# A change to a kernel

A Trainium2 kernel in raw Bass. Each change is traced through the code before it is run; then its result is given, and at the end why.

## The inputs

From the reference program:

~~~python
kernel_name = 'mk_xattn_ffn_d1_seqx_r4_30ac66'
~~~

The reference program's inputs, by name, type and shape:

~~~text
x: float32 [16, 512, 256]
ctx_1024: float32 [16, 1601, 256]
L0_xattn_Wq: float32 [256, 256]
L0_xattn_bq: float32 [256]
L0_xattn_Wk: float32 [256, 256]
L0_xattn_bk: float32 [256]
L0_xattn_Wv: float32 [256, 256]
L0_xattn_bv: float32 [256]
L0_xattn_Wo: float32 [256, 256]
L0_xattn_bo: float32 [256]
L0_ffn_Wr: float32 [256, 16]
L0_ffn_Wg: float32 [16, 256, 128]
L0_ffn_Wu: float32 [16, 256, 128]
L0_ffn_Wd: float32 [16, 128, 256]
L0_ffn_Sg: float32 [256, 256]
L0_ffn_Su: float32 [256, 256]
L0_ffn_Sd: float32 [256, 256]
~~~

## The kernel

This version passes the check below. Parts that the changes do not touch are left out, as marked.

~~~python
from contextlib import ExitStack
import concourse.bass as bass
from concourse import mybir
P = 128
F32 = mybir.dt.float32
BF16 = mybir.dt.bfloat16
I32 = mybir.dt.int32
U32 = mybir.dt.uint32
ALU = mybir.AluOpType
ACT = mybir.ActivationFunctionType
AX_X = mybir.AxisListType.X
TOP_K = 32
ROUNDS = TOP_K // 8
LN_EPS = 1e-5
GONE = -3.0e38
TPB = 4
class Count:
    def __init__(self):
        self.base, self.n = 0, 0
    def next(self):
        self.n += 1
        return self.now()
    def now(self, back=0):
        return self.base + (self.n - back)
    def at(self, base):
        self.base, self.n = base, 0
def since(v, first):
    return not isinstance(v, int) or v >= first
def live(v, lag, n):
    return not isinstance(v, int) or 0 <= v - lag < n
def xattn_moe_kernel(nc, x, ctx_1024, Wq, bq, Wk, bk, Wv, bv, Wo, bo, Wr, Wg, Wu, Wd, Sg, Su, Sd, out):
    B, T, D = x.shape
    S = ctx_1024.shape[1]
    E, _, F = Wg.shape
    FS = Sg.shape[1]
    DC = D // P
    FC = FS // P
    NT = B * T // P
    SF = S // P
    SR = S - SF * P
    SC = SF + 1
    SCALE = float(D) ** -0.5
    assert T == TPB * P and D == 2 * P and F == P and FS == 2 * P and B % 2 == 0 and B >= 6 and 0 < SR < P
    EROWS = B * T + P
    MT = 2 * NT + E
    RING = 8
    TURN = 2 * RING
    assert MT % TURN == 0
    GROUPS = [list(range(g, min(g + 4, SC))) for g in range(0, SC, 4)]
    NG = len(GROUPS)
    CHUNKS = [(c, min(c + 512, S)) for c in range(0, S, 512)]
    TK = 2 * ROUNDS
    RK = 19
    PREP_TURNS = DC * NG + 2 * DC + 1
    BATCH_TURNS = TPB * (NG + 1) + PREP_TURNS + DC + 1 + 2 * FC + TPB // 2 + 1
    def rows(c):
        return P if c < SF else SR
    x_t = x.rearrange("b (j p) d -> p (b j) d", p=P)
    out_t = out.rearrange("b (j p) d -> p (b j) d", p=P)
    with ExitStack() as ctx:
        def sb(name, shape, dt=F32):
            return ctx.enter_context(nc.sbuf_tensor(name, shape, dt))
        def psum(name, shape, dt=F32):
            return ctx.enter_context(nc.psum_tensor(name, shape, dt))
        def sem(name):
            return ctx.enter_context(nc.semaphore(name))
        expert_in = nc.dram_tensor("expert_in", [E * EROWS, D], F32, kind="Internal").ap()
        expert_out = nc.dram_tensor("expert_out", [MT * P, D], F32, kind="Internal").ap()
# ... lines 69 to 97 left out
        before = sb("before", [P, P])
        ones = sb("ones", [P, P])
        iotaE = sb("iotaE", [P, E])
        ebase = sb("ebase", [P, E])
# ... lines 102 to 118 left out
        chosen = sb("chosen", [P, TPB, E])
        cum = sb("cum", [P, TPB + 1, E])
        rank = sb("rank", [P, TPB, E])
        onehot = sb("onehot", [P, TPB, 2, E])
# ... lines 123 to 129 left out
        def weight(buf, i, w):
            return buf[:, i, w * DC * D:(w + 1) * DC * D].rearrange("p (c n) -> p c n", c=DC)
# ... lines 132 to 134 left out
        bq_wide, bv_wide = (work[:, 4, (2 + i) * DC * P + D:(3 + i) * DC * P + D].rearrange("p (c n) -> p c n", c=DC)
                            for i in range(2))
        scoreP = psum("scoreP", [P, 2048])
        turnP = [psum(f"turnP{i}", [P, 512]) for i in range(2)]
        pvP = psum("pvP", [P, 512])
        outP = psum("outP", [P, 512])
        SETUP_COPIES = 7
        NWEIGHTS = 16 * 4
        PADS_PLANNED = 3
        TILES_PLANNED = PADS_PLANNED + 3 + 2 * 4 + 9
        PLAN = TILES_PLANNED + 6
# ... lines 146 to 148 left out
        def reuse(of, n):
            at[0] += n
            assert at[0] <= of.shape[1]
            return of[:, at[0] - n:at[0]]
# ... lines 153 to 156 left out
        Wd_sb = reuse(flat_memT, E * D).rearrange("p (e d) -> p e d", e=E)
        passed = reuse(flat_memT, MT * E).rearrange("p (t e) -> p t e", e=E)
        at[0] = 0
        Wgu0_sb = reuse(flat_work, E * 2 * F).rearrange("p (e f) -> p e f", e=E)
        shifted = reuse(flat_work, 2 * NT * E).rearrange("p (t e) -> p t e", e=E)
        count, tiles, incl0, incl1, excl, shift, gap, padf = (reuse(flat_work, E) for _ in range(8))
        lastt, yrow, tidx, trow = (reuse(flat_work, n) for n in (1, 2 * NT, MT, MT))
        at[0] = 0
        gath = reuse(flat_work, 2 * TPB * 2 * D).rearrange("p (r k d) -> p r k d", r=2 * TPB, k=2)
# ... lines 166 to 174 left out
        at[0] = 0
        iota_t = reuse(flat_probT, MT)
        yrow_i = reuse(flat_probT, 2 * NT).bitcast(I32).rearrange("p (t k) -> p t k", k=2)
        tile_row, tile_expert = (reuse(flat_probT, MT).bitcast(I32) for _ in range(2))
        guP = [scoreP[:, 512 * i:512 * i + 512] for i in range(2)]
        ehTP = [scoreP[:, 512 * i:512 * i + 512] for i in range(2, 4)]
        yP = [pvP, outP]
        s_small = sem("small_loaded")
# ... lines 183 to 191 left out
        s_scored = sem("scores_in_psum")
        s_score = sem("scores_copied")
        s_topk = sem("topk_step")
        s_neg = sem("negmax_ready")
        s_exp = sem("exps_done")
        s_masked = sem("prob_masked")
        s_turn = sem("turned")
        s_turnread = sem("turn_read")
        s_pv = sem("pv_done")
        s_att = sem("att_copied")
        s_proj = sem("proj_done")
# ... lines 203 to 214 left out
        s_rexp = sem("route_exp")
        s_cum = sem("cum_step")
        s_scat = [sem(f"rows_scattered{i}") for i in range(2)]
        s_sact = sem("shared_act")
        s_hid = sem("hidden_step")
        s_down = sem("shared_down_copied")
        s_shared = sem("shared_added")
        s_held = {k: sem(f"held_{k}") for k in ("pool", "dve")}
        s_count = sem("counts_summed")
        s_plan = sem("plan_step")
        s_iota = sem("tile_numbers_made")
        s_zero = sem("zero_rows_made")
        s_pad = sem("pad_rows_written")
# ... lines 228 to 243 left out
        PAIR = 2 * TPB
        NP = B // 2
        def walk(eng, step, turn=None):
            for t in range(PAIR):
                step(t, t // TPB, t % TPB, t // TPB % 2)
            if turn:
                first, per = turn.n, 2 * BATCH_TURNS
                assert first % 2 == 0 and per % 2 == 0
            with eng.Fori(1, NP - 1) as p:
                if turn:
                    turn.at(p * per + (first - per))
                for j in range(PAIR):
                    step(p * PAIR + j, p * 2 + j // TPB, j % TPB, j // TPB)
                assert turn is None or turn.n == per
            if turn:
                turn.at((NP - 2) * per + first)
            for t in range(NT - PAIR, NT + 2 * TPB):
                step(t, t // TPB, t % TPB, t // TPB % 2)
        def ewalk(eng, step):
            for i in range(TURN):
                step(i, i)
            with eng.Fori(1, MT // TURN) as p:
                for r in range(TURN):
                    step(p * TURN + r, r)
            for i in range(MT, MT + 6):
                step(i, i % TURN)
        @block.sync
        def _(sp):
            def load_x(b):
                sp.dma_start(res[:, bass.ds(b * TPB, TPB), :], x_t[:, bass.ds(b * TPB, TPB), :]).then_inc(s_x, 16)
            def load_mem(b, par):
                src = ctx_1024[bass.ds(b, 1), :, :]
                sp.dma_start(mem[:, par, 0:SF, 0:D],
                             src[:, 0:SF * P, :].rearrange("a (c p) d -> p (a c) d", p=P)).then_inc(s_mem[par], 16)
                sp.dma_start(mem[0:SR, par, SF, 0:D],
                             src[:, SF * P:S, :].rearrange("a p d -> p (a d)")).then_inc(s_mem[par], 16)
# ... lines 280 to 293 left out
            def load_gate_up(c, done):
                for w, src in enumerate((Wg, Wu)):
                    for e in range(0, E, E // 2):
                        sp.dma_start(Wgu_sb[c][:, e:e + E // 2, w * F:(w + 1) * F],
                                     src[e:e + E // 2, c * P:(c + 1) * P, :].rearrange("e p f -> p e f")).then_inc(done, 16)
            with sp.Fori(1, NP) as p:
                for par in range(2):
                    b = p * 2 + par
                    sp.wait_ge(s_x, b * 16)
                    load_x(b)
                    sp.wait_ge(s_pv, b * TPB - TPB)
                    load_mem(b, par)
            sp.wait_ge(s_scored, NT)
            sp.wait_ge(s_pv, NT)
            load_gate_up(1, s_late)
            load_gate_up(0, s_late)
# ... lines 310 to 319 left out
            def load_rows(i, r):
                row = sp.value_load(tile_row[0:1, bass.ds(i, 1)], min_val=0, max_val=(E - 1) * EROWS + B * T)
                sp.dma_start(xin[:, r, :], expert_in[bass.ds(row, P), :]).then_inc(s_ein[r], 16)
            for i in range(RING):
                load_rows(i, i)
            with sp.Fori(1, MT // RING) as p:
                for r in range(RING):
                    sp.wait_ge(s_eturn, p * RING + (r + 1 - RING))
                    load_rows(p * RING + r, r)
            with sp.Fori(0, NT // TPB) as p:
                sp.wait_ge(s_final, p * (2 * TPB) + 2 * TPB)
                sp.dma_start(out_t[:, bass.ds(p * TPB, TPB), :], res[:, bass.ds(p * TPB, TPB), :]).then_inc(s_out, 16)
            sp.wait_ge(s_out, NT // TPB * 16)
        @block.gpsimd
        def _(pool):
            nc.gpsimd.memset(ident[:], 0.0).then_inc(s_const, 1)
            nc.gpsimd.memset(ones[:], 1.0).then_inc(s_const, 1)
            nc.gpsimd.memset(eps[:], LN_EPS).then_inc(s_const, 1)
            nc.gpsimd.memset(minus_half[:], -0.5).then_inc(s_const, 1)
            nc.gpsimd.memset(cum[:], 0.0).then_inc(s_const, 1)
            nc.gpsimd.memset(mem[:, :, :, D:D + 1], 1.0).then_inc(s_const, 1)
            nc.gpsimd.iota(iotaE[:], pattern=[[1, E]], base=0, channel_multiplier=0,
                           allow_small_or_imprecise_dtypes=True).then_inc(s_const, 1)
            nc.gpsimd.iota(ebase[:], pattern=[[EROWS, E]], base=0, channel_multiplier=0,
                           allow_small_or_imprecise_dtypes=True).then_inc(s_const, 1)
            pool.wait_ge(s_const, 8)
            nc.gpsimd.affine_select(out=ident[:], in_=ident[:], compare_op=ALU.not_equal, fill=1.0, base=0,
                                    pattern=[[-1, P]], channel_multiplier=1).then_inc(s_const, 1)
            nc.gpsimd.affine_select(out=before[:], in_=ones[:], compare_op=ALU.is_ge, fill=0.0, base=-1,
                                    pattern=[[1, P]], channel_multiplier=-1).then_inc(s_const, 1)
            def rstd_of(mv, to, stats_sem, n, done, k):
                pool.wait_ge(stats_sem, n)
                nc.gpsimd.tensor_tensor(to[:], mv[:, :, 1], eps[:], ALU.add).then_inc(done, 1)
                pool.wait_ge(done, k)
                nc.gpsimd.tensor_tensor(to[:], to[:], minus_half[:], ALU.pow).then_inc(done, 1)
            def add_bias(b):
                pool.wait_ge(s_xn, b * TPB + TPB)
                rb = res[:, bass.ds(b * TPB, TPB), :]
                nc.gpsimd.tensor_tensor(rb, rb, out_bias[:, None, :].to_broadcast([P, TPB, D]), ALU.add).then_inc(s_bias, 1)
            rstd_of(meanvar, rstd, s_ln, 2 * TPB, s_lnp, 1)
            pool.wait_ge(s_setup_c, SETUP_COPIES)
            add_bias(0)
            def step(t, b, j, par):
                if live(t, 2, NT):
                    pool.wait_ge(s_exp, t * 2 - 2)
                    nc.gpsimd.tensor_tensor(prob, prob, rest[:, j % 2, :], ALU.subtract).then_inc(s_masked, 1)
                if j == 1 and live(b, -1, B):
                    rstd_of(meanvar, rstd, s_ln, b * 8 + 16, s_lnp, b * 2 + 3)
                if j == 2 and live(b, 2, B):
                    pool.wait_ge(s_route, b * RK - 2 * RK + 15)
                    for n in range(TPB):
                        if n or since(b, 3):
                            pool.wait_ge(s_cum, b * 5 - 10 + n)
                        nc.gpsimd.tensor_tensor(cum[:, n + 1, :], cum[:, n, :], chosen[:, n, :], ALU.add).then_inc(s_cum, 1)
                if j in (1, 2) and live(b, 2, B):
                    h = j - 1
                    n0 = b * 6 - 12 + 3 * h
                    pool.wait_ge(s_sact, b * 2 - 4 + h + 1)
                    nc.gpsimd.tensor_tensor(gateact[:, 0, :], gateact[:, 0, :], gateact[:, 1, :], ALU.mult).then_inc(s_hid, 1)
                    pool.wait_ge(s_hid, n0 + 1)
                    nc.gpsimd.tensor_tensor(gateact[:, 0, :], gateact[:, 0, :], gateact[:, 1, :], ALU.add).then_inc(s_hid, 1)
                    pool.wait_ge(s_hid, n0 + 2)
                    if since(b, 3):
                        pool.wait_ge(s_down, b - 2)
                    nc.gpsimd.tensor_tensor(hid[:, h, :], gateact[:, 0, :], gateact[:, 2, :], ALU.mult).then_inc(s_hid, 1)
                if j == 2 and live(b, -1, B):
                    add_bias(b + 1)
                if j == 3 and live(b, 1, B):
                    rstd_of(meanvar2, rstd2, s_ln2, b * 8, s_ln2p, b * 2 - 1)
                if j == 3 and live(b, 2, B):
                    pool.wait_ge(s_cum, b * 5 - 10 + TPB)
                    pool.wait_ge(s_rankc, b - 1)
                    pool.sem_inc(s_held["pool"], 1)
                    nc.gpsimd.tensor_copy(cum[:, 0, :], cum[:, TPB, :]).then_inc(s_cum, 1)
                    pool.wait_ge(s_route, b * RK - RK)
                    pool.sem_inc(s_held["pool"], 1)
                    for n in range(TPB):
                        for k in range(2):
                            nc.gpsimd.indirect_dma_start(
                                out=expert_in[:, :], out_offset=bass.IndirectOffsetOnAxis(ap=slot_i[:, par, n, k:k + 1], axis=0),
                                in_=xn2[:, par, n, :], in_offset=None).then_inc(s_scat[par], 16)
                    pool.wait_ge(s_down, b - 1)
                    rb = res[:, bass.ds(b * TPB - 2 * TPB, TPB), :]
                    nc.gpsimd.tensor_tensor(rb, rb, down[:], ALU.add).then_inc(s_shared, 1)
            walk(pool, step)
            pool.wait_ge(s_pv, NT)
            nc.gpsimd.iota(iota_t, pattern=[[1, MT]], base=0, channel_multiplier=0,
                           allow_small_or_imprecise_dtypes=True).then_inc(s_iota, 1)
            for r in range(RING):
                pool.wait_ge(s_ystore[r], MT // RING * 16)
            with pool.Fori(0, NT // (2 * TPB)) as p:
                for h in range(2):
                    pool.wait_ge(s_gidx, p * 2 + h + 1)
                    pool.sem_inc(s_held["pool"], 1)
                    for r in range(TPB):
                        for k in range(2):
                            nc.gpsimd.indirect_dma_start(
                                out=gath[:, h * TPB + r, k, :], out_offset=None, in_=expert_out[:, :],
                                in_offset=bass.IndirectOffsetOnAxis(ap=gidx[:, h, r, k:k + 1], axis=0)).then_inc(s_gath[h * TPB + r], 16)
        @block.scalar
        def _(act):
            turn = Count()
            def take():
                act.wait_ge(s_turn, turn.next())
                return turnP[(turn.n - 1) % 2]
            def signal(to):
                act.wait_ge(s_turnread, turn.now())
                act.sem_inc(to, 1)
            act.wait_ge(s_bcol, 1)
            nc.scalar.activation(bcols[:].rearrange("p n c -> p (n c)"), outP[:, 0:3 * DC], ACT.Copy).then_inc(s_bcol, 1)
            act.wait_ge(s_setup_p, 1)
            nc.scalar.activation(WoT_sb, turnP[0][:].rearrange("p (c n) -> p c n", c=DC), ACT.Copy).then_inc(s_setup_c, 1)
            act.wait_ge(s_setup_p, 2)
            nc.scalar.activation(Aqk[:], turnP[1][:].rearrange("p (c n) -> p c n", c=DC), ACT.Copy).then_inc(s_setup_c, 1)
            act.wait_ge(s_setup_p, 3)
            nc.scalar.activation(a_bias[:], pvP[:, 0:DC], ACT.Copy, scale=SCALE).then_inc(s_setup_c, 1)
            nc.scalar.activation(w_rowc[:], pvP[:, 8:8 + DC], ACT.Copy).then_inc(s_setup_c, 1)
            nc.scalar.activation(rowc0[:], pvP[:, 16:17], ACT.Copy, scale=SCALE).then_inc(s_setup_c, 1)
            act.wait_ge(s_setup_p, 4)
            nc.scalar.activation(Cvo[:], turnP[0][:].rearrange("p (c n) -> p c n", c=DC), ACT.Copy).then_inc(s_setup_c, 1)
            act.wait_ge(s_setup_p, 5)
            nc.scalar.activation(out_bias[:], outP[:, 0:D], ACT.Copy).then_inc(s_setup_c, 1)
            def copy_memT(h, q):
                for g in GROUPS:
                    w = sum(rows(c) for c in g)
                    src = take()
                    nc.scalar.activation(memT[:, q, h, g[0] * P:g[0] * P + w], src[:, 0:w], ACT.Copy).then_inc(s_turnread, 1)
            def copy_xnT():
                for c in range(DC):
                    src = take()
                    nc.scalar.activation(xnT[:, c, :], src[:], ACT.Copy).then_inc(s_turnread, 1)
            def copy_qT(b, q):
                for c in range(DC):
                    src = take()
                    nc.scalar.activation(qT[:, c, :], src[:], ACT.Identity, scale=SCALE,
                                         bias=a_bias[:, c:c + 1]).then_inc(s_turnread, 1)
                src = take()
                nc.scalar.activation(rowc[:], src[:, 0:TPB], ACT.Identity, scale=SCALE, bias=rowc0[:, 0:1]).then_inc(s_turnread, 1)
            act.wait_ge(s_setup_c, SETUP_COPIES)
            for h in range(DC):
# ... lines 460 to 462 left out
            def step(t, b, j, par):
# ... lines 464 to 466 left out
                if live(t, 0, NT):
                    if j == 0:
                        act.wait_ge(s_turnread, turn.now())
                    act.wait_ge(s_scored, t + 1)
                    if since(t, 2):
                        act.wait_ge(s_topk, t * TK - 2 * TK + 2)
                        act.wait_ge(s_exp, t * 2 - 3)
                    nc.scalar.activation(score[:, j % 2, :], scoreP[:, 0:S], ACT.Identity,
                                         bias=rowc[:, j:j + 1]).then_inc(s_score, 1)
                if live(t, 3, NT):
                    src = take()
                    if since(t, 4):
                        act.wait_ge(s_proj, t - 3)
                    nc.scalar.activation(attT[:], src[:, 0:D].rearrange("p (c n) -> p c n", c=DC), ACT.Copy).then_inc(s_turnread, 1)
                if j == 0 and live(b, 2, B):
                    for c in range(DC):
                        src = take()
                        nc.scalar.activation(xn2T[:, c, :], src[:], ACT.Copy).then_inc(s_turnread, 1)
                    src = take()
                    nc.scalar.activation(logit[:], src[:, 0:TPB * E].rearrange("p (j e) -> p j e", e=E),
                                         ACT.Copy).then_inc(s_turnread, 1)
                    signal(s_logit)
                if live(t, 2, NT):
                    for g in GROUPS:
                        src = take()
                        if g[0] == 0 and since(t, 3):
                            act.wait_ge(s_pv, t - 2)
                        r = rows(g[-1])
                        nc.scalar.activation(probT[0:r, g[0]:g[-1] + 1, :],
                                             src[0:r, 0:len(g) * P].rearrange("p (c n) -> p c n", n=P),
                                             ACT.Copy).then_inc(s_turnread, 1)
                if j == 2 and live(b, 2, B):
                    src = take()
                    nc.scalar.activation(rank[:], src[:, 0:TPB * E].rearrange("p (j e) -> p j e", e=E),
                                         ACT.Copy).then_inc(s_turnread, 1)
                    signal(s_rankc)
                if live(t, 1, NT):
# ... lines 504 to 511 left out
                if live(t, 2, NT):
                    act.wait_ge(s_pv, t - 1)
                    if since(t, 4):
                        act.wait_ge(s_proj, t - 3)
                        act.wait_ge(s_rsum, t - 3)
                    nc.scalar.activation(att[:, j % 2, :], pvP[:, 0:D + 1], ACT.Copy).then_inc(s_att, 1)
                if j in (0, 1) and live(b, 2, B):
# ... lines 519 to 524 left out
                    nc.scalar.activation(gateact[:, 0, :], src[:], ACT.Tanh, scale=0.5)
                    nc.scalar.activation(gateact[:, 1, :], src[:], ACT.Copy).then_inc(s_turnread, 1)
                    src = take()
                    nc.scalar.activation(gateact[:, 2, :], src[:], ACT.Copy, scale=0.5).then_inc(s_turnread, 1)
                    signal(s_sact)
                if j in (2, 3) and live(b, -1, B):
# ... lines 531 to 535 left out
                if j == 2 and live(b, 2, B):
                    for n in range(0, TPB, 2):
# ... lines 538 to 540 left out
                        nc.scalar.activation(down[:, n:n + 2, :], src[:].rearrange("p (c n) -> p c n", c=2),
                                             ACT.Copy).then_inc(s_turnread, 1)
                    signal(s_down)
            walk(act, step, turn)
            def estep(i, r):
                if live(i, 2, MT):
                    q = r % 2
                    act.wait_ge(s_gu, i - 1)
                    if since(i, 4):
                        act.wait_ge(s_eh, i * 2 - 6)
                    nc.scalar.activation(etanh[:, q, :], guP[q][:, 0:F], ACT.Tanh, scale=0.5).then_inc(s_eact, 1)
                if live(i, 0, MT):
                    act.wait_ge(s_eturn, i + 1)
                    nc.scalar.activation(xinT[:, r % 2], turnP[r % 2][:, 0:D].rearrange("p (c n) -> p c n", c=DC),
                                         ACT.Copy).then_inc(s_eturnc, 1)
                if live(i, 5, MT):
                    q = (r - 5) % RING
                    act.wait_ge(s_y, i - 4)
                    act.dma_start(expert_out[bass.ds(i * P - 5 * P, P), :], yout[:, q % (RING // 2), :]).then_inc(s_ystore[q], 16)
                if live(i, 4, MT):
                    q = (r - 4) % RING
                    act.wait_ge(s_ydone, i - 3)
# ... lines 563 to 568 left out
        def _(dve):
            def stats1(b):
                dve.wait_ge(s_x, b * 16 + 16)
                if since(b, 1):
                    dve.wait_ge(s_xn, b * TPB)
                dve.sem_inc(s_held["dve"], 1)
                for n in range(TPB):
                    nc.vector.bn_stats(stats[:, n, :], res[:, b * TPB + n, :]).then_inc(s_ln, 1)
                dve.wait_ge(s_ln, b * 8 + TPB)
                dve.sem_inc(s_held["dve"], 1)
                for n in range(TPB):
                    nc.vector.bn_aggr(meanvar[:, n, :], stats[:, n, :]).then_inc(s_ln, 1)
            def normed1(b):
                dve.wait_ge(s_lnp, b * 2 + 2)
                if since(b, 1):
                    dve.wait_ge(s_scored, b * TPB - TPB + 1)
                for n in range(TPB):
                    nc.vector.tensor_scalar(xn[:, n, :], res[:, b * TPB + n, :], meanvar[:, n, 0:1], rstd[:, n:n + 1],
                                            ALU.subtract, ALU.mult).then_inc(s_xn, 1)
            dve.wait_ge(s_const, 10)
            dve.wait_ge(s_bcol, 2)
            for c in range(DC):
                nc.vector.tensor_scalar(bq_wide[:, c, :], ones[:], bcols[:, 0, c:c + 1], None, ALU.mult).then_inc(s_wide, 1)
                nc.vector.tensor_scalar(bv_wide[:, c, :], ones[:], bcols[:, 2, c:c + 1], None, ALU.mult).then_inc(s_wide, 1)
            stats1(0)
            normed1(0)
            def step(t, b, j, par):
# ... lines 596 to 654 left out
                    for n in range(TPB):
                        nc.vector.max(rtop[:, n, :], rexp[:, n, :]).then_inc(s_route, 1)
                    dve.wait_ge(s_route, r0 + 7)
                    dve.sem_inc(s_held["dve"], 1)
                    for n in range(TPB):
                        nc.vector.max_index(ridx[:, n, :], rtop[:, n, :], rexp[:, n, :]).then_inc(s_route, 1)
                    nc.vector.tensor_tensor(gates[:, mt, :], rtop[:, :, 0:2], rinv[:, :, None].to_broadcast([P, TPB, 2]),
                                            ALU.mult).then_inc(s_route, 1)
                    dve.wait_ge(s_route, r0 + 12)
                    nc.vector.tensor_copy(choice[:, mt, :], ridx[:, :, 0:2]).then_inc(s_route, 1)
                    dve.wait_ge(s_route, r0 + 13)
                    nc.vector.tensor_tensor(onehot[:], iotaE[:, None, None, :].to_broadcast([P, TPB, 2, E]),
                                            choice[:, mt, :, None].to_broadcast([P, TPB, 2, E]), ALU.is_equal).then_inc(s_route, 1)
                    dve.wait_ge(s_route, r0 + 14)
                    if since(b, 3):
                        dve.wait_ge(s_rankc, b - 2)
                    nc.vector.tensor_tensor(chosen[:], onehot[:, :, 0, :], onehot[:, :, 1, :], ALU.add).then_inc(s_route, 1)
                if live(t, 0, NT):
                    q, k0 = j % 2, t * TK
                    dve.wait_ge(s_score, t + 1)
                    if since(t, 2):
                        dve.wait_ge(s_exp, t * 2 - 2)
                        dve.wait_ge(s_masked, t - 1)
                    dve.sem_inc(s_held["dve"], 1)
                    nc.vector.max(best[:, q, 0:8], score[:, q, :]).then_inc(s_topk, 1)
                    dve.wait_ge(s_topk, k0 + 1)
                    nc.vector.tensor_scalar(negmax[:, q:q + 1], best[:, q, 0:1], -1.0, None, ALU.mult).then_inc(s_neg, 1)
                    nc.vector.match_replace(rest[:, q, :], best[:, q, 0:8], score[:, q, :], GONE).then_inc(s_topk, 1)
                    between()
                    for n in range(1, ROUNDS):
                        b8 = best[:, q, 8 * n:8 * n + 8]
                        dve.wait_ge(s_topk, k0 + 2 * n)
                        dve.sem_inc(s_held["dve"], 1)
                        nc.vector.max(b8, rest[:, q, :]).then_inc(s_topk, 1)
                        dve.wait_ge(s_topk, k0 + 2 * n + 1)
                        dve.sem_inc(s_held["dve"], 1)
                        nc.vector.match_replace(rest[:, q, :], b8, rest[:, q, :], GONE).then_inc(s_topk, 1)
                else:
                    between()
            walk(dve, step)
            done = Count()
            def then(ins):
                ins.then_inc(s_plan, 1)
                dve.wait_ge(s_plan, done.next())
            dve.wait_ge(s_count, 1)
            dve.wait_ge(s_iota, 1)
            nc.vector.memset(zero_rows, 0.0).then_inc(s_zero, 1)
            then(nc.vector.tensor_copy(count, turnP[0][:, 0:E]))
            then(nc.vector.tensor_tensor(padf, count, ebase[:], ALU.add))
            then(nc.vector.tensor_copy(pad_row[:], padf))
            assert done.n == PADS_PLANNED
            then(nc.vector.tensor_scalar(tiles_i[:], count, 1.0 / P, (P - 1.0) / P - 0.5 + 0.5 / P, ALU.mult, ALU.add))
            then(nc.vector.tensor_copy(tiles, tiles_i[:]))
            then(nc.vector.tensor_copy(incl[0], tiles))
            n, a = 1, 0
            while n < E:
                then(nc.vector.tensor_copy(incl[1 - a][:, 0:n], incl[a][:, 0:n]))
                then(nc.vector.tensor_tensor(incl[1 - a][:, n:E], incl[a][:, n:E], incl[a][:, 0:E - n], ALU.add))
                n, a = 2 * n, 1 - a
            upto = incl[a]
            then(nc.vector.tensor_scalar(lastt, upto[:, E - 1:E], -1.0, None, ALU.add))
            then(nc.vector.tensor_scalar(tidx, iota_t, lastt, None, ALU.min))
            then(nc.vector.tensor_tensor(passed, tidx[:, :, None].to_broadcast([P, MT, E]),
                                         upto[:, None, :].to_broadcast([P, MT, E]), ALU.is_ge))
            then(nc.vector.tensor_reduce(trow, passed, AX_X, ALU.add))
            then(nc.vector.tensor_copy(tile_expert, trow))
            then(nc.vector.tensor_scalar(gap, tiles, -float(P), float(EROWS), ALU.mult, ALU.add))
            then(nc.vector.tensor_tensor(passed, passed, gap[:, None, :].to_broadcast([P, MT, E]), ALU.mult))
            then(nc.vector.tensor_reduce(trow, passed, AX_X, ALU.add))
            then(nc.vector.scalar_tensor_tensor(out=tile_row, in0=tidx, scalar=float(P), in1=trow, op0=ALU.mult, op1=ALU.add))
            assert done.n == TILES_PLANNED
            then(nc.vector.tensor_tensor(excl, upto, tiles, ALU.subtract))
            then(nc.vector.scalar_tensor_tensor(out=shift, in0=excl, scalar=float(P), in1=ebase[:], op0=ALU.mult, op1=ALU.subtract))
            then(nc.vector.tensor_tensor(shifted, iotaE[:, None, :].to_broadcast([P, 2 * NT, E]),
                                         choice[:].rearrange("p t k -> p (t k)")[:, :, None].to_broadcast([P, 2 * NT, E]),
                                         ALU.is_equal))
            then(nc.vector.tensor_tensor(shifted, shifted, shift[:, None, :].to_broadcast([P, 2 * NT, E]), ALU.mult))
            then(nc.vector.tensor_reduce(yrow, shifted, AX_X, ALU.add))
            then(nc.vector.tensor_tensor(yrow_i.rearrange("p t k -> p (t k)"), yrow,
                                         slot[:].rearrange("p t k -> p (t k)"), ALU.add))
            assert done.n == PLAN
            def estep(i, r):
                if live(i, 2, MT):
                    q = r % 2
                    g, u = guP[q][:, 0:F], guP[q][:, F:2 * F]
                    dve.wait_ge(s_eact, i - 1)
                    if since(i, 4):
                        dve.wait_ge(s_ehT, i - 3)
                    nc.vector.scalar_tensor_tensor(out=ehid[:, q, :], in0=etanh[:, q, :], scalar=1.0, in1=g,
                                                   op0=ALU.add, op1=ALU.mult).then_inc(s_eh, 1)
                    dve.wait_ge(s_eh, i * 2 - 3)
                    nc.vector.scalar_tensor_tensor(out=ehid[:, q, :], in0=ehid[:, q, :], scalar=0.5, in1=u,
                                                   op0=ALU.mult, op1=ALU.mult).then_inc(s_eh, 1)
                if live(i, 3, MT):
                    q = (r - 3) % 2
                    dve.wait_ge(s_ehT, i - 2)
                    if since(i, 5):
                        dve.wait_ge(s_ydone, i - 4)
                    nc.vector.tensor_copy(ehidT[:, q, :], ehTP[q][:, 0:P]).then_inc(s_ehTc, 1)
            ewalk(dve, estep)
            dve.wait_ge(s_shared, B)
            def indices(p, h):
                nc.vector.tensor_copy(gidx[:, h, :, :], yrow_i[:, bass.ds(p * 2 * TPB + h * TPB, TPB), :]).then_inc(s_gidx, 1)
            def add_up(p, h):
                for r in range(TPB):
                    tile = p * 2 * TPB + h * TPB + r
                    rr = res[:, tile, :]
                    dve.wait_ge(s_gath[h * TPB + r], p * 32 + 32)
                    for k in range(2):
                        if k:
                            dve.wait_ge(s_final, tile * 2 + 1)
                        nc.vector.scalar_tensor_tensor(out=rr, in0=gath[:, h * TPB + r, k, :], scalar=gates[:, tile, k:k + 1], in1=rr,
                                                       op0=ALU.mult, op1=ALU.add).then_inc(s_final, 1)
                dve.wait_ge(s_final, p * (4 * TPB) + (h + 1) * 2 * TPB)
# ... lines 769 to 778 left out
        def _(pe):
# ... lines 780 to 782 left out
            for oc in range(DC):
                for c in range(DC):
                    mm = pe.transpose(turnP[0][:, oc * D + c * P:oc * D + (c + 1) * P], Wo_sb[:, c, oc * P:(oc + 1) * P], ident[:])
            mm.then_inc(s_setup_p, 1)
            def product(to, terms):
                for n, (lhsT, rhs) in enumerate(terms):
                    mm = pe.matmul(to, lhsT, rhs, start=(n == 0), stop=(n == len(terms) - 1))
                return mm
            for c in range(DC):
                mm = product(turnP[1][:, c * D:(c + 1) * D], [(Wq_sb[:, o, c * P:(c + 1) * P], Wk_sb[:, o, :]) for o in range(DC)])
            mm.then_inc(s_setup_p, 1)
            pe.wait_ge(s_bcol, 2)
            pe.wait_ge(s_wide, 2 * DC)
            for c in range(DC):
                product(pvP[:, c:c + 1], [(Wk_sb[:, o, c * P:(c + 1) * P], bcols[:, 0, o:o + 1]) for o in range(DC)])
                product(pvP[:, 8 + c:9 + c], [(Wq_sb[:, o, c * P:(c + 1) * P], bcols[:, 1, o:o + 1]) for o in range(DC)])
            product(pvP[:, 16:17], [(bq_wide[:, o, :], bcols[:, 1, o:o + 1]) for o in range(DC)]).then_inc(s_setup_p, 1)
            pe.wait_ge(s_setup_c, 1)
            for c in range(DC):
                mm = product(turnP[0][:, c * D:(c + 1) * D], [(Wv_sb[:, o, c * P:(c + 1) * P], WoT_sb[:, o, :]) for o in range(DC)])
            mm.then_inc(s_setup_p, 1)
            product(outP[:, 0:D], [(bv_wide[:, o, :], WoT_sb[:, o, :]) for o in range(DC)]
                    + [(ones[0:1, :], bo_row[0:1, :])]).then_inc(s_setup_p, 1)
            pe.wait_ge(s_setup_c, SETUP_COPIES)
            turn = Count()
            def give():
                n = turn.next()
                if not isinstance(n, int) or n > 2:
                    pe.wait_ge(s_turnread, turn.now(2))
                return turnP[(turn.n - 1) % 2]
            def turn_mem(b, h, q):
                if h == 0:
                    pe.wait_ge(s_mem[q], (b - q) * 16 + 32)
                for g in GROUPS:
                    to = give()
                    for n, c in enumerate(g):
                        mm = pe.transpose(to[:, n * P:n * P + rows(c)], mem[0:rows(c), q, c, h * P:(h + 1) * P],
                                          ident[0:rows(c), 0:rows(c)])
                    mm.then_inc(s_turn, 1)
            def turn_xn(src, ready, n0):
                pe.wait_ge(ready, n0)
                for c in range(DC):
                    to = give()
                    for n in range(TPB):
                        mm = pe.transpose(to[:, n * P:(n + 1) * P], src(n, c), ident[:])
                    mm.then_inc(s_turn, 1)
            def query(b):
                pe.wait_ge(s_turnread, turn.now())
                for c in range(DC):
                    product(give()[:], [(Aqk[:, k, c * P:(c + 1) * P], xnT[:, k, :]) for k in range(DC)]).then_inc(s_turn, 1)
                to = give()
                for n in range(TPB):
                    mm = product(to[:, n:n + 1], [(xnT[:, k, n * P:(n + 1) * P], w_rowc[:, k:k + 1]) for k in range(DC)])
                mm.then_inc(s_turn, 1)
            def xn_part(n, c):
                return xn[:, n, c * P:(c + 1) * P]
            for h in range(DC):
                turn_mem(0, h, 0)
            turn_xn(xn_part, s_xn, TPB)
            query(0)
            def step(t, b, j, par):
                if live(t, 0, NT):
                    if j == 0:
                        pe.wait_ge(s_turnread, turn.now())
                    if since(t, 1):
                        pe.wait_ge(s_score, t)
                    for a, z in CHUNKS:
                        mm = product(scoreP[:, a:z], [(qT[:, k, j * P:(j + 1) * P], memT[:, par, k, a:z]) for k in range(DC)])
                    mm.then_inc(s_scored, 1)
                if live(t, 3, NT):
                    pe.wait_ge(s_att, t - 2)
                    to = give()
                    attT_copied = turn.now()
                    for c in range(DC):
                        mm = pe.transpose(to[:, c * P:(c + 1) * P], att[:, (j - 3) % 2, c * P:(c + 1) * P], ident[:])
                    mm.then_inc(s_turn, 1)
                if j == 0 and live(b, 2, B):
                    turn_xn(lambda n, c: xn2[:, par, n, c * P:(c + 1) * P], s_xn2, b * TPB - TPB)
                    pe.wait_ge(s_turnread, turn.now())
                    if isinstance(b, int) and b == 2 or not isinstance(b, int):
                        pe.wait_ge(s_weights, NWEIGHTS)
                    to = give()
                    for n in range(TPB):
                        mm = product(to[:, n * E:(n + 1) * E], [(xn2T[:, k, n * P:(n + 1) * P], Wr_sb[:, k, :]) for k in range(DC)])
                    mm.then_inc(s_turn, 1)
                def turn_prob(g):
                    to = give()
                    for n, c in enumerate(g):
                        mm = pe.transpose(to[0:rows(c), n * P:(n + 1) * P], prob[:, c * P:c * P + rows(c)], ident[:])
                    mm.then_inc(s_turn, 1)
                    return turn.now()
                copied = []
                if live(t, 2, NT):
                    pe.wait_ge(s_masked, t - 1)
                    copied = [turn_prob(g) for g in GROUPS[:2]]
                if live(t, 3, NT):
                    pe.wait_ge(s_turnread, attT_copied)
                    if since(t, 4):
                        pe.wait_ge(s_res, t - 3)
                    product(outP[:, 0:D], [(attT[:, k, :], Cvo[:, k, :]) for k in range(DC)]).then_inc(s_proj, 1)
                if live(t, 2, NT):
                    mq = par if j >= 2 else (par + 1) % 2
                    if since(t, 3):
                        pe.wait_ge(s_att, t - 2)
                    for i, g in enumerate(GROUPS):
                        pe.wait_ge(s_turnread, copied[i])
                        for c in g:
                            mm = pe.matmul(pvP[:, 0:D + 1], probT[0:rows(c), c, :], mem[0:rows(c), mq, c, :],
                                           start=(c == 0), stop=(c == SC - 1))
                        if i + 2 < NG:
                            copied.append(turn_prob(GROUPS[i + 2]))
                    mm.then_inc(s_pv, 1)
                if j == 2 and live(b, 2, B):
                    pe.wait_ge(s_route, b * RK - 2 * RK + 15)
                    pe.wait_ge(s_cum, b * 5 - 10 + TPB)
                    product(give()[:, 0:TPB * E],
                            [(before[:], chosen[:].rearrange("p j e -> p (j e)")),
                             (ones[:], cum[:, 0:TPB, :].rearrange("p j e -> p (j e)"))]).then_inc(s_turn, 1)
                if j in (0, 1) and live(b, 2, B):
                    for w in range(2):
                        f = w * FS + j * P
                        product(give()[:], [(Sgu_sb[:, k, f:f + P], xn2T[:, k, :]) for k in range(DC)]).then_inc(s_turn, 1)
                if j in (2, 3) and live(b, -1, B):
                    turn_mem(b + 1, j - 2, (par + 1) % 2)
                if j == 2 and live(b, -1, B):
                    turn_xn(xn_part, s_xn, b * TPB + 2 * TPB)
                if j == 3 and live(b, -1, B):
                    query(b + 1)
                if j == 2 and live(b, 2, B):
                    pe.wait_ge(s_hid, b * 6 - 6)
                    for n in range(0, TPB, 2):
                        to = give()
                        for m in range(2):
                            mm = product(to[:, m * D:(m + 1) * D],
                                         [(hid[:, f, (n + m) * P:(n + m + 1) * P], Sd_sb[:, f, :]) for f in range(FC)])
                        mm.then_inc(s_turn, 1)
            walk(pe, step, turn)
            pe.wait_ge(s_cum, 5 * B)
            pe.wait_ge(s_turnread, turn.now())
            product(turnP[0][:, 0:E], [(ones[:], cum[:, 0, :])]).then_inc(s_count, 1)
            pe.wait_ge(s_plan, TILES_PLANNED)
            pe.wait_ge(s_res, NT)
            pe.wait_ge(s_late, 144)
            expert = {}
            def know(i, r, lag):
                if live(i, lag, MT) and r - lag not in expert:
                    expert[r - lag] = pe.value_load(tile_expert[0:1, bass.ds(i - lag, 1)], min_val=0, max_val=E - 1)
            def estep(i, r):
                if r == 0:
                    expert.clear()
                    know(i, r, 2)
                    know(i, r, 4)
                if live(i, 2, MT):
                    q = r % 2
                    e_gu = expert[r - 2]
                    pe.wait_ge(s_eturnc, i - 1)
                    if since(i, 4):
                        pe.wait_ge(s_eh, i * 2 - 6)
                    product(guP[q][:, 0:2 * F], [(xinT[:, q, k, :], Wgu_sb[k][:, bass.ds(e_gu, 1), :]) for k in range(DC)]).then_inc(s_gu, 1)
                if r < TURN - 1:
                    know(i + 1, r + 1, 2)
                    know(i + 1, r + 1, 4)
                if live(i, 0, MT):
                    pe.wait_ge(s_ein[r % RING], (i - r % RING) * 2 + 16)
                    if since(i, 2):
                        pe.wait_ge(s_eturnc, i - 1)
                    for c in range(DC):
                        mm = pe.transpose(turnP[r % 2][:, c * P:(c + 1) * P], xin[:, r % RING, c * P:(c + 1) * P], ident[:])
                    mm.then_inc(s_eturn, 1)
                if live(i, 4, MT):
                    q = r % 2
                    pe.wait_ge(s_ehTc, i - 3)
                    if since(i, 6):
                        pe.wait_ge(s_y, i - 5)
                    product(yP[q][:, 0:D], [(ehidT[:, q, :], Wd_sb[:, bass.ds(expert[r - 4], 1), :])]).then_inc(s_ydone, 1)
                if live(i, 3, MT):
                    q = (r - 3) % 2
                    pe.wait_ge(s_eh, i * 2 - 4)
                    if since(i, 5):
                        pe.wait_ge(s_ehTc, i - 4)
                    pe.transpose(ehTP[q][:, 0:P], ehid[:, q, :], ident[:]).then_inc(s_ehT, 1)
            ewalk(pe, estep)
_INS = ["x", "ctx_1024", "L0_xattn_Wq", "L0_xattn_bq", "L0_xattn_Wk", "L0_xattn_bk", "L0_xattn_Wv", "L0_xattn_bv",
        "L0_xattn_Wo", "L0_xattn_bo", "L0_ffn_Wr", "L0_ffn_Wg", "L0_ffn_Wu", "L0_ffn_Wd", "L0_ffn_Sg", "L0_ffn_Su", "L0_ffn_Sd"]
def kernel(**inputs):
# ... lines 968 to 973 left out
    for name in _INS:
        a = _np.ascontiguousarray(inputs[name])
        arrays[f"in_{name}_dram"] = a
        args.append(nc.dram_tensor(f"in_{name}_dram", a.shape, _mybir.dt.from_np(a.dtype), kind="ExternalInput").ap())
    shape = _np.shape(inputs["x"])
    args.append(nc.dram_tensor("out_0_dram", shape, _mybir.dt.float32, kind="ExternalOutput").ap())
# ... lines 980 to 983 left out
~~~

## The check

Each version is built for the chip and then run in the instruction-level simulator with its race detector on. The run must end, and the outputs must be finite and agree with the reference within bounds. A version can fail by a data race, a semaphore race, a deadlock, NaN or inf, wrong values, a read of memory that it has not written, or a refusal by the build. The simulator fills memory that was never written with NaN and refuses most reads of bytes that still belong to an earlier tile.

## Change 1, to the kernel above

~~~diff
--- before.py
+++ after.py
@@ -363,6 +363,10 @@
                 if live(t, 2, NT):
                     pool.wait_ge(s_exp, t * 2 - 2)
                     nc.gpsimd.tensor_tensor(prob, prob, rest[:, j % 2, :], ALU.subtract).then_inc(s_masked, 1)
+                if isinstance(b, int) and b == B + 1 and j == 0:
+                    pool.wait_ge(s_pv, NT)
+                    nc.gpsimd.iota(iota_t, pattern=[[1, MT]], base=0, channel_multiplier=0,
+                                   allow_small_or_imprecise_dtypes=True).then_inc(s_iota, 1)
                 if j == 1 and live(b, -1, B):
                     rstd_of(meanvar, rstd, s_ln, b * 8 + 16, s_lnp, b * 2 + 3)
                 if j == 2 and live(b, 2, B):
@@ -402,9 +406,6 @@
                     rb = res[:, bass.ds(b * TPB - 2 * TPB, TPB), :]
                     nc.gpsimd.tensor_tensor(rb, rb, down[:], ALU.add).then_inc(s_shared, 1)
             walk(pool, step)
-            pool.wait_ge(s_pv, NT)
-            nc.gpsimd.iota(iota_t, pattern=[[1, MT]], base=0, channel_multiplier=0,
-                           allow_small_or_imprecise_dtypes=True).then_inc(s_iota, 1)
             for r in range(RING):
                 pool.wait_ge(s_ystore[r], MT // RING * 16)
             with pool.Fori(0, NT // (2 * TPB)) as p:
@@ -697,9 +698,9 @@
                 ins.then_inc(s_plan, 1)
                 dve.wait_ge(s_plan, done.next())
             dve.wait_ge(s_count, 1)
-            dve.wait_ge(s_iota, 1)
+            dve.wait_ge(s_pv, NT)
             nc.vector.memset(zero_rows, 0.0).then_inc(s_zero, 1)
-            then(nc.vector.tensor_copy(count, turnP[0][:, 0:E]))
+            then(nc.vector.tensor_copy(count, scoreP[:, 0:E]))
             then(nc.vector.tensor_tensor(padf, count, ebase[:], ALU.add))
             then(nc.vector.tensor_copy(pad_row[:], padf))
             assert done.n == PADS_PLANNED
@@ -713,6 +714,7 @@
                 n, a = 2 * n, 1 - a
             upto = incl[a]
             then(nc.vector.tensor_scalar(lastt, upto[:, E - 1:E], -1.0, None, ALU.add))
+            dve.wait_ge(s_iota, 1)
             then(nc.vector.tensor_scalar(tidx, iota_t, lastt, None, ALU.min))
             then(nc.vector.tensor_tensor(passed, tidx[:, :, None].to_broadcast([P, MT, E]),
                                          upto[:, None, :].to_broadcast([P, MT, E]), ALU.is_ge))
@@ -880,6 +882,10 @@
                     if since(t, 4):
                         pe.wait_ge(s_res, t - 3)
                     product(outP[:, 0:D], [(attT[:, k, :], Cvo[:, k, :]) for k in range(DC)]).then_inc(s_proj, 1)
+                if isinstance(b, int) and b == B + 1 and j == 2:
+                    pe.wait_ge(s_score, NT)
+                    pe.wait_ge(s_cum, 5 * B - 5 + TPB)
+                    product(scoreP[:, 0:E], [(ones[:], cum[:, TPB, :])]).then_inc(s_count, 1)
                 if live(t, 2, NT):
                     mq = par if j >= 2 else (par + 1) % 2
                     if since(t, 3):
@@ -917,9 +923,7 @@
                                          [(hid[:, f, (n + m) * P:(n + m + 1) * P], Sd_sb[:, f, :]) for f in range(FC)])
                         mm.then_inc(s_turn, 1)
             walk(pe, step, turn)
-            pe.wait_ge(s_cum, 5 * B)
             pe.wait_ge(s_turnread, turn.now())
-            product(turnP[0][:, 0:E], [(ones[:], cum[:, 0, :])]).then_inc(s_count, 1)
             pe.wait_ge(s_plan, TILES_PLANNED)
             pe.wait_ge(s_res, NT)
             pe.wait_ge(s_late, 144)
~~~

### Trace

1. Hunks in order.
 - Pool `step`: at `b == B + 1 and j == 0`, adds `wait_ge(s_pv, NT)` and the `iota` into `iota_t` (part of `flat_probT`), which increments `s_iota`.
 - Pool tail: the same wait and `iota` are removed after `walk`.
 - DVE plan head: `wait_ge(s_iota, 1)` becomes `wait_ge(s_pv, NT)`; `count` is copied from `scoreP[:, 0:E]` instead of `turnP[0][:, 0:E]`.
 - DVE plan: `wait_ge(s_iota, 1)` now stands before the `tidx` instruction.
 - PE `step`: at `b == B + 1 and j == 2`, adds waits `s_score >= NT` and `s_cum >= 5 * B - 5 + TPB`, and a product of `ones` and `cum[:, TPB, :]` into `scoreP[:, 0:E]`, which increments `s_count`.
 - PE tail: `wait_ge(s_cum, 5 * B)` and the old product are removed; the `s_turnread` wait stays.

2. How often the guarded blocks are emitted. `walk` calls `step` with integer `b` of 0 and 1 for t = 0..7, with a loop expression in `Fori`, and with integers B-2..B+1 for t = NT-8..NT+7. With B = 6, NT = 24: b = 7 occurs at t = 28..31, in the tail only. The `iota` is emitted once (t = 28) and the product once (t = 30). `s_iota` and `s_count` each get one increment, as their waits for 1 expect. No `give()` or `take()` is added, so turn parity and `BATCH_TURNS` stand.

3. Can Pool hang at t = NT+4 on `s_pv >= NT`? PE increments `s_pv` under `live(t, 2, NT)`, the last time at t = NT+1. That needs `s_masked` up to NT, which Pool issues at its own step t = NT+1, three steps earlier. Other producers for that step also belong to earlier steps. No Pool instruction after the `iota` feeds it, so the wait is met.

4. Does the `iota` overwrite live bytes? `iota_t` lies over `probT`. ACT writes `probT`, and PE reads it in the `pvP` matmuls. `s_pv` reaches NT on the last of these, and the matmuls themselves waited on `s_turnread` for ACT's writes. The Trainium skill's TensorE page says matmuls start and complete in program order, so one increment on the last covers the group. Every reader and writer of `probT` is finished. The other views in `flat_probT` are written by DVE after its own `s_pv` wait.

5. Is the value right? Batch n gives `s_cum` four adds and one copy. For b = B+1 the adds wait at `b * 5 - 10 + n` and end at 5B-5+4 = 5B-1, equal to the new wait 5B-5+TPB. For B = 6 this is 29, with the copy the 30th. `cum[:, TPB, :]` then holds the running count over all batches. The old operand `cum[:, 0, :]` was the copy of just that (`tensor_copy(cum[:, 0, :], cum[:, TPB, :])`). The sum over partitions through `ones` is therefore the same number. After the 29th increment nobody writes `cum[:, TPB, :]`; Pool's copy only reads it and writes block 0.

6. Does PE stopping at 29 in step t = NT+6 close a cycle? Pool reaches those adds at j = 2, after the j = 1 half of the shared FFN, which needs `s_sact` from ACT on turns PE gave at j = 1. The adds need `s_route` up to 15 of the last batch, from logits given at j = 0. None needs a later PE instruction. The rank product in the same PE step already waits `b * 5 - 10 + TPB`, the same 29, with nothing active between: `live(t, 2, NT)` and `live(t, 3, NT)` are both false at NT+6. The cycle suspicion closes there.

7. `scoreP` as destination. Its last score is for tile NT-1, read by ACT's `activation(score[...], scoreP[:, 0:S], ...)` incrementing `s_score`; the total is NT, which PE waits for. The product has `start=True`, which clears bits over bank 0 of `scoreP` only, where no group is open. Its shape is legal: 128x128 stationary, E moving columns, fp32 output in one bank.

8. Next use of bank 0: `guP[0]` in the expert phase. PE first waits `s_plan >= TILES_PLANNED`, and the DVE copy out of `scoreP` is the first `then`, worth `s_plan` = 1. DVE reads only after `s_count`, and ACT has ended its score reads. No two engines meet in this bank. The old `turnP[0]` product is gone, and expert transposes into `turnP` still follow `wait_ge(s_turnread, turn.now())`.

9. What did `s_iota` at the plan head cover? It followed the whole Pool walk. DVE's plan can now run while Pool still does hidden products, scatters and the shared add, ACT copies `down`, and PE does the shared down matmuls. Writes before the moved wait go to `zero_rows`, `count`, `padf`, `pad_row`, `tiles_i`, `tiles`, `incl` and `lastt`. The `flat_work` names sit over what `work` held; `work[:, 4, ...]` is setup scratch there, and the passing code has SP load `Wgu_sb[0]` into `flat_work` after `s_scored` and `s_pv` reach NT. Are the remaining bytes of `flat_work` dead then too? The declarations of `score`, `rest`, `prob` and `work` are left out, but those scratch buffers end with the last masked tile, before `s_pv` = NT. DVE now waits for that value itself.

10. `passed` lies in `flat_memT`; `memT` is last read by the scores, before `s_score` = NT and hence before `s_count`. `zero_rows` is declared in left-out lines. If it lay over `mem`, `s_pv` would cover it; if over a shared-FFN buffer such as `hid`, it would race. No printed line shows the latter.

11. Did the old wait also order DVE's own `slot` writes before `yrow_i` reads them? Formerly Pool's `wait_ge(s_route, b * RK - RK)` preceded the `iota`, so `s_iota` implied all 19 route steps. The skill's VectorE page warns that the same engine does not make a read after write safe. `choice` is closed by the printed `wait_ge(s_route, r0 + 13)`, and `gates` by `r0 + 12`. The lines producing `slot` and `slot_i` (steps 16 to 19) are left out. `slot_i` is an index form read by Pool's scatter, and a step deriving it from `slot` would have to wait on `slot`; that cannot be confirmed. Some 25 waited plan steps separate write and read, so stale values are not a concern.

12. Other users of the lost order. The final adds into `res` keep `wait_ge(s_shared, B)`. The scatters' own semaphores `s_scat` are unchanged; the old `iota` proved only that scatters were issued, never landed, so SP needed its own wait before `load_rows` (left-out lines). Pad rows start at `count + ebase`, beyond the scattered rows. `s_cum >= 5 * B` at the PE tail protected only the read of `cum[:, 0, :]`, now gone.

13. `s_iota` before `tidx`: this is the first read of `iota_t`, so the number row is complete. The `then` counts are unchanged, so `PADS_PLANNED`, `TILES_PLANNED` and `PLAN` hold.

14. Weighing. No cycle, count error or bank conflict appears in printed lines, and the totals are the same numbers. The riskiest new access is the count product into `scoreP`, closed by `pe.wait_ge(s_score, NT)` before it and by `s_plan` before `guP[0]`. What remains is hidden: the place of `zero_rows`, where a data race would be the failure. The forecast is a pass.

Verdict before the run: it passes the check (chance of passing: 77 in 100).

### Result

The version passed the check.

## Why change 1 passed

A near version failed with a data race:

~~~text
PsumBankConflict: PSUM bank conflict (core 0): PE WRITE(turnP0) and the earlier Activation READ(turnP0) both use PSUM bank 4, partitions 0-31, and nothing orders them: the earlier instruction is Activation instruction #1047 and engine PE is only synchronized with Activation instructions through #1046.
Prior Instruction I-2719 : ACT Activation wait:S[hidden_step]>=96 out=[dt.float32@gateact_set:[[1536, 128], [1, 512]]] in=[dt.float32@turnP0_set:[[512, 128], [1, 512]], 0, 1, 0] func=ActivationFunctionType.Copy  update:S[turn_read]++1
[cut]
~~~

From that version to this one:

~~~diff
--- before.py
+++ after.py
@@ -924,4 +924,5 @@
                         mm.then_inc(s_turn, 1)
             walk(pe, step, turn)
+            pe.wait_ge(s_turnread, turn.now())
             pe.wait_ge(s_plan, TILES_PLANNED)
             pe.wait_ge(s_res, NT)
~~~

The weak place is the reuse of `turnP` once the count product moves to `scoreP`. In the kernel above, the tail's `pe.wait_ge(s_turnread, turn.now())` stood before the `turnP[0]` product. With that product gone the wait looks spare, yet the expert transposes into `turnP[r % 2]` still need it.

`give()` waits only for `turn.now(2)`, so after the last `give()` the copies of the last two turns are not yet awaited. `s_count`, `s_plan` and `s_ein` do not replace the wait: the count product and the `iota` now come before the last `down` copies, and Pool issues the last scatters before its `s_down` wait.

The near version lacked the line. Its message names a PE write to turnP0 against an Activation Copy from turnP0, of 512 columns, waiting `hidden_step>=96`. That is likely the first `down` copy of the last batch: 96 fits 6B with B = 16, and the `gateact_set` output suggests `down` shares those bytes (declaration left out). PE was synchronized through #1046, not #1047, as a two-turn lag predicts.

The deciding rule is the message's: two engines on one PSUM bank need an order. The Trainium skill's PSUM page agrees, by bank and quadrant. Keeping the line orders both copies before the transposes; the pass settles nothing about the chip.

The trace in hindsight. The forecast was right. Step 8 decided it: expert transposes "still follow `wait_ge(s_turnread, turn.now())`". Step 14 named the `scoreP` product as the riskiest access instead, which is ordered by `s_score`.

Step 6 is false at "on turns PE gave at j = 1": Pool at j = 1 has h = 0 and waits `s_sact` for 2B-1, which ACT signals from the turns PE gave at j = 0. The conclusion there still holds.

Steps 9 to 12 rested partly on left-out lines: the place of `zero_rows`, the scratch buffers, the last waits on `slot`, and SP's wait before `load_rows`. The pass shows no race reported on them in this run.

To carry over. When an instruction is moved to another PSUM bank, check whether the wait beside its old place also guards later writes to the old bank, counting how many turns the producer's lagged wait leaves unawaited.
